# Gated graph attention layer, then two graph attention blocks

A Trainium2 kernel in Tile, and a series of changes to it. Each change is traced through the code, then its result is given.

The kernel handles 64 graphs of 256 nodes in groups of two, so a group has 512 tokens in four tiles of 128. TensorE transposes the activations and projects them into PSUM. VectorE adds `L` or `A` to the scores and takes the row maximum, and ScalarE computes the exponentials with their sums. Five weight matrices and the small vectors stay in `const`, while the rotating tiles come from `data`, `work`, `small` and the eight PSUM banks of `psum`. Tile adds the waits, mainly from the tracked accesses of tiles and from the reuse of slots under one tag. `staggered` traces the scores of one unit before the weighting of the unit in front of it.

## The inputs

The reference program's inputs, by name, type and shape:

~~~text
x: float32 [64, 256, 512]
adj: float32 [64, 256, 256]
L0_gnn_W_q: float32 [512, 512]
L0_gnn_b_q: float32 [512]
L0_gnn_W_k: float32 [512, 512]
L0_gnn_b_k: float32 [512]
L0_gnn_W_v: float32 [512, 512]
L0_gnn_b_v: float32 [512]
L0_gnn_w_g: float32 [1024]
L0_gnn_b_g: float32 []
L1_gnn_W1: float32 [512, 512]
L1_gnn_a_src1: float32 [8, 64]
L1_gnn_a_dst1: float32 [8, 64]
L1_gnn_g1: float32 [512]
L1_gnn_b1: float32 [512]
L1_gnn_W2: float32 [512, 512]
L1_gnn_a_src2: float32 [1, 512]
L1_gnn_a_dst2: float32 [1, 512]
L1_gnn_g2: float32 [512]
L1_gnn_b2: float32 [512]
~~~

## The kernel

This version passes the check below.

~~~python
from contextlib import ExitStack
import concourse.bass as bass
import concourse.tile as tile
from concourse import mybir
from concourse.masks import make_identity
from concourse._compat import with_exitstack
F32 = mybir.dt.float32
AF = mybir.ActivationFunctionType
ALU = mybir.AluOpType
AX = mybir.AxisListType
P = 128
H = 8
LOW = -3.0e38
@with_exitstack
def kernel_body(
    ctx: ExitStack,
    tc: tile.TileContext,
    x: bass.AP,
    adj: bass.AP,
    W_q: bass.AP,
    b_q: bass.AP,
    W_k: bass.AP,
    b_k: bass.AP,
    W_v: bass.AP,
    b_v: bass.AP,
    w_g: bass.AP,
    b_g: bass.AP,
    W1: bass.AP,
    a_src1: bass.AP,
    a_dst1: bass.AP,
    g1: bass.AP,
    b1: bass.AP,
    W2: bass.AP,
    a_src2: bass.AP,
    a_dst2: bass.AP,
    g2: bass.AP,
    b2: bass.AP,
    out: bass.AP,
):
    nc = tc.nc
    B, N, D = x.shape
    KC = D // P
    NT = N // P
    GB = 2
    T = GB * NT
    TOK = T * P
    DH = D // H
    SCALE = 1.0 / 8.0
    assert (N, D, DH) == (256, 512, 64) and B % GB == 0
    const = ctx.enter_context(tc.tile_pool(name="const", bufs=1))
    nc.scalar.preload_act_table_set("natural_log_exp_and_others")
    ident = const.tile([P, P], F32, name="ident")
    make_identity(nc, ident)
    eps0 = const.tile([P, 1], F32, name="eps0")
    nc.gpsimd.memset(eps0, 1e-9)
    mhalf = const.tile([P, 1], F32, name="mhalf")
    nc.gpsimd.memset(mhalf, -0.5)
    sel8 = const.tile([2 * H, H, P], F32, name="sel8")
    nc.gpsimd.memset(sel8, 0.0)
    nc.gpsimd.affine_select(
        out=sel8, in_=sel8, compare_op=ALU.not_equal, fill=1.0, base=-H,
        pattern=[[-1, H], [0, P]], channel_multiplier=1,
    )
    sel1 = const.tile([2, 1, P], F32, name="sel1")
    nc.gpsimd.memset(sel1, 0.0)
    nc.gpsimd.affine_select(
        out=sel1, in_=sel1, compare_op=ALU.not_equal, fill=1.0, base=-1,
        pattern=[[0, 1], [0, P]], channel_multiplier=1,
    )
    def load_weight(name, w):
        t = const.tile([P, KC, D], F32, name=name)
        nc.sync.dma_start(out=t, in_=w.rearrange("(c p) f -> p c f", p=P))
        return t
    def load_columns(name, v):
        t = const.tile([P, KC], F32, name=name)
        with nc.allow_non_contiguous_dma(reason="a vector of 512, once"):
            nc.scalar.dma_start(out=t, in_=v.rearrange("(c p) -> p c", p=P))
        return t
    def load_rows(name, v, pool=const):
        t = pool.tile([P, D], F32, name=name, tag=name)
        nc.scalar.dma_start(out=t, in_=v.partition_broadcast(P))
        return t
    wq = load_weight("wq", W_q)
    bq = load_columns("bq", b_q)
    bk = load_columns("bk", b_k)
    bq8 = const.tile([P, KC], F32, name="bq8")
    nc.vector.tensor_scalar(bq8, bq, SCALE, None, ALU.mult)
    wac = const.tile([P, KC, 2], F32, name="wac")
    with nc.allow_non_contiguous_dma(reason="a vector of 1024, once"):
        for i in range(2):
            nc.scalar.dma_start(
                out=wac[:, :, i], in_=w_g[i * D : (i + 1) * D].rearrange("(c p) -> p c", p=P)
            )
    bg = const.tile([P, 1], F32, name="bg")
    nc.scalar.dma_start(out=bg, in_=b_g.partition_broadcast(P))
    wk = load_weight("wk", W_k)
    wv = load_weight("wv", W_v)
    bv = load_rows("bv", b_v)
    w1 = load_weight("w1", W1)
    w2 = load_weight("w2", W2)
    ln1 = (load_columns("g1c", g1), load_columns("b1c", b1))
    ln2 = (load_columns("g2c", g2), load_columns("b2c", b2))
    def fold(setup, name, w, a_src, a_dst, heads):
        ws = const.tile([P, KC, 2 * heads], F32, name=name)
        for i, a in enumerate((a_src, a_dst)):
            row = load_rows("arow", a.rearrange("h d -> (h d)"), pool=setup)
            for kc in range(KC):
                prod = setup.tile([P, D], F32, name="prod", tag="prod")
                nc.vector.tensor_mul(prod, w[:, kc, :], row)
                nc.vector.tensor_reduce(
                    ws[:, kc, i * heads : (i + 1) * heads],
                    prod.rearrange("p (h d) -> p h d", h=heads),
                    AX.X,
                    ALU.add,
                )
        return ws
    with tc.tile_pool(name="setup", bufs=2) as setup:
        wst1 = fold(setup, "wst1", w1, a_src1, a_dst1, H)
        wst2 = fold(setup, "wst2", w2, a_src2, a_dst2, 1)
    data = ctx.enter_context(tc.tile_pool(name="data", bufs=2))
    work = ctx.enter_context(tc.tile_pool(name="work", bufs=2))
    small = ctx.enter_context(tc.tile_pool(name="small", bufs=4))
    psum = ctx.enter_context(tc.tile_pool(name="psum", bufs=2, space=bass.MemoryType.PSUM))
    def ps(tag):
        return psum.tile([P, 512], F32, name=f"ps_{tag}", tag=tag)
    evac = [0]
    def evacuate(dst, src):
        evac[0] += 1
        if evac[0] % 2:
            nc.vector.tensor_copy(dst, src)
        else:
            nc.scalar.copy(dst, src)
    def transposed(tiles, affine=None):
        xT = data.tile([P, KC, TOK], F32, name="xT", tag="xT")
        for kc in range(KC):
            pt = ps("tr")
            for t in range(T):
                nc.tensor.transpose(
                    pt[:, t * P : (t + 1) * P], tiles[t][:, kc * P : (kc + 1) * P], ident
                )
            if affine is None:
                evacuate(xT[:, kc, :], pt)
            else:
                g, b = affine
                nc.vector.tensor_scalar(
                    xT[:, kc, :], pt, g[:, kc : kc + 1], b[:, kc : kc + 1], ALU.mult, ALU.add
                )
        return xT
    def project(xT, w, t):
        pm = ps("mm")
        for kc in range(KC):
            nc.tensor.matmul(
                pm, xT[:, kc, t * P : (t + 1) * P], w[:, kc, :],
                start=(kc == 0), stop=(kc == KC - 1),
            )
        return pm
    def source_target(xT, ws, heads, bias=None):
        n = 2 * heads
        pm = ps("mm")
        for kc in range(KC):
            nc.tensor.matmul(
                pm[:n, :TOK], ws[:, kc, :], xT[:, kc, :], start=(kc == 0), stop=(kc == KC - 1)
            )
        rows = work.tile([2 * H, TOK], F32, name="rows", tag="rows")
        nc.scalar.copy(rows[:n, :], pm[:n, :TOK])
        pt = ps("tr")
        for t in range(T):
            nc.tensor.transpose(
                pt[:, t * n : (t + 1) * n], rows[:n, t * P : (t + 1) * P], ident[:n, :n]
            )
        cols = work.tile([P, T, 2 * H], F32, name="cols", tag="cols")
        src = pt[:, : T * n].rearrange("p (t n) -> p t n", n=n)
        if bias is None:
            nc.vector.tensor_copy(cols[:, :, :n], src)
        else:
            nc.vector.tensor_scalar(cols[:, :, :n], src, bias, None, ALU.add)
        return rows, cols
    def softmax(E, mx, heads):
        nmx = small.tile([P, H], F32, name="nmx", tag="nmx")
        nc.vector.tensor_scalar(nmx[:, :heads], mx[:, :heads], -1.0, None, ALU.mult)
        sums = small.tile([P, H], F32, name="sums", tag="sums")
        for h in range(heads):
            nc.scalar.activation(
                E[:, h, :], E[:, h, :], AF.Exp,
                bias=nmx[:, h : h + 1], accum_out=sums[:, h : h + 1],
            )
        rinv = small.tile([P, H], F32, name="rinv", tag="rinv")
        nc.vector.reciprocal(rinv[:, :heads], sums[:, :heads])
        return rinv
    def new_scores(heads):
        E = work.tile([P, heads, N], F32, name="E", tag=f"E{heads}", bufs=4)
        mx = small.tile([P, H], F32, name="mx", tag="mx")
        return E, mx
    def add_and_max(E, mx, h, scores, bias):
        nc.vector.tensor_tensor_reduce(
            out=E[:, h, :], in0=scores, in1=bias, scale=1.0, scalar=LOW,
            op0=ALU.add, op1=ALU.max, accum_out=mx[:, h : h + 1],
        )
    def weigh(E, rinv, V, g, heads):
        av = ps("av")
        width = D // heads
        per = 4 // NT
        for h0 in range(0, heads, per):
            hs = range(h0, min(h0 + per, heads))
            pt = ps("tr")
            w = len(hs) * N
            for h in hs:
                for j in range(NT):
                    c = ((h - h0) * NT + j) * P
                    nc.tensor.transpose(pt[:, c : c + P], E[:, h, j * P : (j + 1) * P], ident)
            ET = work.tile([P, 512], F32, name="ET", tag="ET", bufs=4)
            evacuate(ET[:, :w], pt[:, :w])
            for h in hs:
                for j in range(NT):
                    c = ((h - h0) * NT + j) * P
                    nc.tensor.matmul(
                        av[:, h * width : (h + 1) * width],
                        ET[:, c : c + P],
                        V[:, g * NT + j, h * width : (h + 1) * width],
                        start=(j == 0), stop=(j == NT - 1),
                    )
        return av
    def add_heads(X, t, av, rinv):
        o = work.tile([P, D], F32, name="o", tag="o")
        nc.vector.tensor_tensor(
            o.rearrange("p (h d) -> p h d", h=H),
            av.rearrange("p (h d) -> p h d", h=H),
            rinv.unsqueeze(2).to_broadcast([P, H, DH]),
            ALU.mult,
        )
        nc.gpsimd.tensor_tensor(X[:, t, :], X[:, t, :], o, ALU.add)
    def normed(X):
        tiles = []
        for t in range(T):
            st = small.tile([P, 6], F32, name="st", tag="st")
            nc.vector.bn_stats(st, X[:, t, :])
            mv = small.tile([P, 2], F32, name="mv", tag="mv")
            nc.vector.bn_aggr(mv, st)
            var = small.tile([P, 1], F32, name="var", tag="var")
            nc.vector.tensor_scalar(var, mv[:, 1:2], 1e-6, None, ALU.add)
            rstd = small.tile([P, 1], F32, name="rstd", tag="rstd")
            nc.gpsimd.tensor_tensor(rstd, var, mhalf, ALU.pow)
            z = work.tile([P, D], F32, name="z", tag="z", bufs=4)
            nc.vector.tensor_scalar(z, X[:, t, :], mv[:, 0:1], rstd, ALU.subtract, ALU.mult)
            tiles.append(z)
        return tiles
    def staggered(units, first, second):
        before = None
        for u in units:
            state = first(u)
            if before is not None:
                second(*before)
            before = (u, state)
        second(*before)
    def group(gi):
        b0 = gi * GB
        X = data.tile([P, T, D], F32, name="X", tag="X")
        nc.sync.dma_start(out=X, in_=x[b0 : b0 + GB].rearrange("b (i p) d -> p (b i) d", p=P))
        A = data.tile([P, T, N], F32, name="A", tag="A")
        nc.sync.dma_start(out=A, in_=adj[b0 : b0 + GB].rearrange("b (i p) j -> p (b i) j", p=P))
        L = data.tile([P, T, N], F32, name="L", tag="L")
        nc.scalar.activation(L, A, AF.Ln, bias=eps0)
        xT = transposed([X[:, t, :] for t in range(T)])
        rows, cols = source_target(xT, wac, 1, bias=bg)
        pc = ps("mm")
        nc.tensor.matmul(pc, sel1[:, 0, :], rows[:2, :], start=True, stop=True)
        for t in range(T):
            g = t // NT
            nc.vector.scalar_tensor_tensor(
                L[:, t, :], L[:, t, :], cols[:, t, 0:1], pc[:, g * N : (g + 1) * N],
                ALU.add, ALU.add,
            )
        QT = data.tile([P, KC, TOK], F32, name="QT", tag="QT")
        KT = data.tile([P, KC, TOK], F32, name="KT", tag="KT")
        for dst, w, b, s in ((QT, wq, bq8, SCALE), (KT, wk, bk, 1.0)):
            for m in range(KC):
                pm = ps("mm")
                for kc in range(KC):
                    nc.tensor.matmul(
                        pm, w[:, kc, m * P : (m + 1) * P], xT[:, kc, :],
                        start=(kc == 0), stop=(kc == KC - 1),
                    )
                nc.scalar.activation(dst[:, m, :], pm, AF.Identity, bias=b[:, m : m + 1], scale=s)
        V = data.tile([P, T, D], F32, name="V", tag="V")
        for t in range(T):
            nc.vector.tensor_tensor(V[:, t, :], project(xT, wv, t), bv, ALU.add)
        def scores0(t):
            g = t // NT
            E, mx = new_scores(H)
            for q in range(0, H, 4):
                banks = [ps("sc"), ps("sc")]
                for h in range(q, q + 4):
                    lo = (h % 2) * DH
                    c = (h - q) // 2 * N
                    nc.tensor.matmul(
                        banks[h % 2][:, c : c + N],
                        QT[lo : lo + DH, h // 2, t * P : (t + 1) * P],
                        KT[lo : lo + DH, h // 2, g * N : (g + 1) * N],
                        start=True, stop=True,
                    )
                for h in range(q, q + 4):
                    c = (h - q) // 2 * N
                    add_and_max(E, mx, h, banks[h % 2][:, c : c + N], L[:, t, :])
            return E, softmax(E, mx, H)
        def values0(t, state):
            E, rinv = state
            add_heads(X, t, weigh(E, rinv, V, t // NT, H), rinv)
        staggered(range(T), scores0, values0)
        xT = transposed(normed(X), ln1)
        rows, cols = source_target(xT, wst1, H)
        V1 = data.tile([P, T, D], F32, name="V1", tag="V")
        for t in range(T):
            evacuate(V1[:, t, :], project(xT, w1, t))
        def leaky(rows, cols, sel, heads, g):
            got = [new_scores(heads) for _ in range(NT)]
            per = min(heads, 2)
            for h0 in range(0, heads, per):
                sc = ps("sc")
                for h in range(h0, h0 + per):
                    nc.tensor.matmul(
                        sc[:, (h - h0) * N : (h - h0 + 1) * N],
                        sel[:, h, :],
                        rows[: 2 * heads, g * N : (g + 1) * N],
                        start=True, stop=True,
                    )
                for i in range(NT):
                    for h in range(h0, h0 + per):
                        nc.scalar.activation(
                            got[i][0][:, h, :], sc[:, (h - h0) * N : (h - h0 + 1) * N],
                            AF.Identity, bias=cols[:, g * NT + i, h : h + 1],
                        )
            done = []
            for i, (E, mx) in enumerate(got):
                nc.vector.scalar_tensor_tensor(E, E, 0.2, E, ALU.mult, ALU.max)
                for h in range(heads):
                    add_and_max(E, mx, h, E[:, h, :], A[:, g * NT + i, :])
                done.append((E, softmax(E, mx, heads)))
            return done
        def values1(g, state):
            for i, (E, rinv) in enumerate(state):
                add_heads(X, g * NT + i, weigh(E, rinv, V1, g, H), rinv)
        staggered(range(GB), lambda g: leaky(rows, cols, sel8, H, g), values1)
        xT = transposed(normed(X), ln2)
        rows, cols = source_target(xT, wst2, 1)
        V2 = data.tile([P, T, D], F32, name="V2", tag="V")
        for t in range(T):
            evacuate(V2[:, t, :], project(xT, w2, t))
        def values2(g, state):
            for i, (E, rinv) in enumerate(state):
                t = g * NT + i
                av = weigh(E, rinv, V2, g, 1)
                o = work.tile([P, D], F32, name="o", tag="o")
                nc.vector.scalar_tensor_tensor(
                    o, av, rinv[:, 0:1], X[:, t, :], ALU.mult, ALU.add
                )
                nc.sync.dma_start(out=out[b0 + g, i * P : (i + 1) * P, :], in_=o)
        staggered(range(GB), lambda g: leaky(rows, cols, sel1, 1, g), values2)
    for gi in range(B // GB):
        group(gi)
_INS = [
    "x", "adj",
    "L0_gnn_W_q", "L0_gnn_b_q", "L0_gnn_W_k", "L0_gnn_b_k", "L0_gnn_W_v", "L0_gnn_b_v",
    "L0_gnn_w_g", "L0_gnn_b_g",
    "L1_gnn_W1", "L1_gnn_a_src1", "L1_gnn_a_dst1", "L1_gnn_g1", "L1_gnn_b1",
    "L1_gnn_W2", "L1_gnn_a_src2", "L1_gnn_a_dst2", "L1_gnn_g2", "L1_gnn_b2",
]
_OUTS = [((64, 256, 512), "float32")]
def kernel(**inputs):
    import numpy as _np
    import concourse.bacc as _bacc
    import concourse.tile as _tile
    from concourse import mybir as _mybir
    from concourse.bass_utils import run_bass_kernel_spmd as _run
    nc = _bacc.Bacc("TRN2", target_bir_lowering=False, num_devices=1)
    arrays, args = {}, []
    for name in _INS:
        a = _np.asarray(inputs[name])
        a = _np.ascontiguousarray(a.reshape(a.shape or (1,)))
        arrays[f"in_{name}_dram"] = a
        args.append(nc.dram_tensor(f"in_{name}_dram", a.shape, _mybir.dt.from_np(a.dtype), kind="ExternalInput").ap())
    for i, (shape, dtype) in enumerate(_OUTS):
        dt = _mybir.dt.from_np(_np.dtype(dtype))
        args.append(nc.dram_tensor(f"out_{i}_dram", shape, dt, kind="ExternalOutput").ap())
    with _tile.TileContext(nc) as tc:
        kernel_body(tc, *args)
    r = _run(nc, [arrays], core_ids=[0])
    got = tuple(r.results[0][f"out_{i}_dram"] for i in range(len(_OUTS)))
    return got[0]
~~~

## The check

Each version is built for the chip and then run in the instruction-level simulator with its race detector on. The run must end, and the outputs must be finite and agree with the reference within bounds. A version can fail by a data race (a PSUM bank conflict among them), a semaphore race, a deadlock, NaN or inf, wrong values, a read of memory that it has not written, or a refusal by the build. The simulator fills memory that was never written with NaN and refuses most reads of bytes that still belong to an earlier tile. Tile gives a tile its slot at its first write; tiles of one tag take their slots in the order in which the code first writes them, while other ready work may be reordered; a deadlock over slots is found when the kernel is built.

## Change 1, to the kernel above

~~~diff
--- before.py
+++ after.py
@@ -11,6 +11,7 @@
 P = 128
 H = 8
 LOW = -3.0e38
+STEPS = 20
 @with_exitstack
 def kernel_body(
     ctx: ExitStack,
@@ -244,14 +245,6 @@
             nc.vector.tensor_scalar(z, X[:, t, :], mv[:, 0:1], rstd, ALU.subtract, ALU.mult)
             tiles.append(z)
         return tiles
-    def staggered(units, first, second):
-        before = None
-        for u in units:
-            state = first(u)
-            if before is not None:
-                second(*before)
-            before = (u, state)
-        second(*before)
     def group(gi):
         b0 = gi * GB
         X = data.tile([P, T, D], F32, name="X", tag="X")
@@ -261,6 +254,7 @@
         L = data.tile([P, T, N], F32, name="L", tag="L")
         nc.scalar.activation(L, A, AF.Ln, bias=eps0)
         xT = transposed([X[:, t, :] for t in range(T)])
+        yield
         rows, cols = source_target(xT, wac, 1, bias=bg)
         pc = ps("mm")
         nc.tensor.matmul(pc, sel1[:, 0, :], rows[:2, :], start=True, stop=True)
@@ -281,9 +275,11 @@
                         start=(kc == 0), stop=(kc == KC - 1),
                     )
                 nc.scalar.activation(dst[:, m, :], pm, AF.Identity, bias=b[:, m : m + 1], scale=s)
+            yield
         V = data.tile([P, T, D], F32, name="V", tag="V")
         for t in range(T):
             nc.vector.tensor_tensor(V[:, t, :], project(xT, wv, t), bv, ALU.add)
+        yield
         def scores0(t):
             g = t // NT
             E, mx = new_scores(H)
@@ -305,12 +301,20 @@
         def values0(t, state):
             E, rinv = state
             add_heads(X, t, weigh(E, rinv, V, t // NT, H), rinv)
-        staggered(range(T), scores0, values0)
+        state = scores0(0)
+        yield
+        for t in range(T):
+            ahead = scores0(t + 1) if t + 1 < T else None
+            values0(t, state)
+            state = ahead
+            yield
         xT = transposed(normed(X), ln1)
+        yield
         rows, cols = source_target(xT, wst1, H)
         V1 = data.tile([P, T, D], F32, name="V1", tag="V")
         for t in range(T):
             evacuate(V1[:, t, :], project(xT, w1, t))
+        yield
         def leaky(rows, cols, sel, heads, g):
             got = [new_scores(heads) for _ in range(NT)]
             per = min(heads, 2)
@@ -339,12 +343,18 @@
         def values1(g, state):
             for i, (E, rinv) in enumerate(state):
                 add_heads(X, g * NT + i, weigh(E, rinv, V1, g, H), rinv)
-        staggered(range(GB), lambda g: leaky(rows, cols, sel8, H, g), values1)
+        for g in range(GB):
+            state = leaky(rows, cols, sel8, H, g)
+            yield
+            values1(g, state)
+            yield
         xT = transposed(normed(X), ln2)
+        yield
         rows, cols = source_target(xT, wst2, 1)
         V2 = data.tile([P, T, D], F32, name="V2", tag="V")
         for t in range(T):
             evacuate(V2[:, t, :], project(xT, w2, t))
+        yield
         def values2(g, state):
             for i, (E, rinv) in enumerate(state):
                 t = g * NT + i
@@ -354,9 +364,25 @@
                     o, av, rinv[:, 0:1], X[:, t, :], ALU.mult, ALU.add
                 )
                 nc.sync.dma_start(out=out[b0 + g, i * P : (i + 1) * P, :], in_=o)
-        staggered(range(GB), lambda g: leaky(rows, cols, sel1, 1, g), values2)
-    for gi in range(B // GB):
-        group(gi)
+        for g in range(GB):
+            state = leaky(rows, cols, sel1, 1, g)
+            yield
+            values2(g, state)
+            yield
+    running = []
+    started = 0
+    while running or started < B // GB:
+        if started < B // GB and (
+            not running or (len(running) == 1 and running[0][1] >= STEPS // 2)
+        ):
+            running.append([group(started), 0])
+            started += 1
+        for r in list(running):
+            try:
+                next(r[0])
+                r[1] += 1
+            except StopIteration:
+                running.remove(r)
 _INS = [
     "x", "adj",
     "L0_gnn_W_q", "L0_gnn_b_q", "L0_gnn_W_k", "L0_gnn_b_k", "L0_gnn_W_v", "L0_gnn_b_v",
~~~

The change turns `group` into a generator, replaces the `staggered` calls with loops that yield, and adds a driver that steps up to two groups in turn. Two things are to be checked: whether the slots of every shared tag, such as `V`, `xT`, `rows` and `E8`, come free in the order the interleaved first writes need, and whether the driver runs every group to its end.

A group yields 21 times, and `running[0][1] >= STEPS // 2` admits a second only after 10 steps, so the older leads by 10 or 12. `X`, `A`, `L`, `QT` and `KT` have one tile per group and two slots. `V` tiles are first written in steps 4, 11 and 17 and last read in steps 9, 15 and 21. Each takes the slot of its own or an older group's tile already read out; only the first group's first two find fresh slots. `xT` (steps 1-4, 10-11, 16-17) and `rows` (2, 11-14, 17-20) likewise find slots fresh or already read out.

The older group's last `E8` read is in step 15, which list order puts before the younger's step 5. A `rinv` tile is read one step after its write, and the tile four writes back is two or more rounds old. No PSUM tile crosses a yield.

The driver loops while `running or started < B // GB`, with 32 groups. Only `StopIteration` removes one, and the last `out` store precedes the 21st yield. Every group reaches its end.

Verdict: it passes the check.

Result: the version passed the check.

## Change 2, to the kernel above

~~~diff
--- before.py
+++ after.py
@@ -48,6 +48,10 @@
     SCALE = 1.0 / 8.0
     assert (N, D, DH) == (256, 512, 64) and B % GB == 0
     const = ctx.enter_context(tc.tile_pool(name="const", bufs=1))
+    data = ctx.enter_context(tc.tile_pool(name="data", bufs=2))
+    work = ctx.enter_context(tc.tile_pool(name="work", bufs=2))
+    small = ctx.enter_context(tc.tile_pool(name="small", bufs=4))
+    psum = ctx.enter_context(tc.tile_pool(name="psum", bufs=2, space=bass.MemoryType.PSUM))
     nc.scalar.preload_act_table_set("natural_log_exp_and_others")
     ident = const.tile([P, P], F32, name="ident")
     make_identity(nc, ident)
@@ -100,12 +104,12 @@
     w2 = load_weight("w2", W2)
     ln1 = (load_columns("g1c", g1), load_columns("b1c", b1))
     ln2 = (load_columns("g2c", g2), load_columns("b2c", b2))
-    def fold(setup, name, w, a_src, a_dst, heads):
+    def fold(name, w, a_src, a_dst, heads):
         ws = const.tile([P, KC, 2 * heads], F32, name=name)
         for i, a in enumerate((a_src, a_dst)):
-            row = load_rows("arow", a.rearrange("h d -> (h d)"), pool=setup)
+            row = load_rows("arow", a.rearrange("h d -> (h d)"), pool=work)
             for kc in range(KC):
-                prod = setup.tile([P, D], F32, name="prod", tag="prod")
+                prod = work.tile([P, D], F32, name="prod", tag="prod", bufs=1)
                 nc.vector.tensor_mul(prod, w[:, kc, :], row)
                 nc.vector.tensor_reduce(
                     ws[:, kc, i * heads : (i + 1) * heads],
@@ -114,13 +118,8 @@
                     ALU.add,
                 )
         return ws
-    with tc.tile_pool(name="setup", bufs=2) as setup:
-        wst1 = fold(setup, "wst1", w1, a_src1, a_dst1, H)
-        wst2 = fold(setup, "wst2", w2, a_src2, a_dst2, 1)
-    data = ctx.enter_context(tc.tile_pool(name="data", bufs=2))
-    work = ctx.enter_context(tc.tile_pool(name="work", bufs=2))
-    small = ctx.enter_context(tc.tile_pool(name="small", bufs=4))
-    psum = ctx.enter_context(tc.tile_pool(name="psum", bufs=2, space=bass.MemoryType.PSUM))
+    wst1 = fold("wst1", w1, a_src1, a_dst1, H)
+    wst2 = fold("wst2", w2, a_src2, a_dst2, 1)
     def ps(tag):
         return psum.tile([P, 512], F32, name=f"ps_{tag}", tag=tag)
     evac = [0]
~~~

The change opens the main pools before the constants are built, and moves the tiles `arow` and `prod` of `fold` from the scoped `setup` pool into `work`. Two things are to be checked: whether each reuse of the single `prod` slot waits for the `tensor_reduce` that reads it, and whether all pools fit SBUF together with `arow` and `prod` in `work`.

`fold` draws 16 `prod` tiles over its two calls, all for one slot. `nc.vector.tensor_mul` writes each tile and `nc.vector.tensor_reduce` reads it before the code reaches the next `tensor_mul`. A slot passes on only when every access of its earlier tile is done, so each reuse waits for its reader, and no circle arises.

For the space, per partition: in `const` five weights take 40 KiB, `sel8` 4, `bv` 2, `ident` and `sel1` 0.5 each and `wst1` 0.25, which is 47.25 before the short columns. In `data`, five tags of 8 KiB and two of 4 make 48, and two slots make 96. The Trainium skill's page "SBUF — State Buffer" leaves 208 KiB of the 224 after the descriptor scratch, so under 65 KiB remain.

`work` needs `rows` 4, `cols` 0.5, `E8` 32, `E1` 4, `ET` 8, `o` 4 and `z` 8, which is 60.5 KiB. `arow` adds two slots of 2 KiB and `prod` one, 6 KiB more, and the pool stays open to the end. `work` exceeds what remains and cannot be placed.

Verdict: the build refuses it.

Result: the version was refused by the build.

~~~text
ValueError: Not enough space for pool "work" with 66.5 kb per partition, max_allocated=0 in MemoryType.SB. There was 64.21875 kb per partition left
  Pool allocated at kernel.py:52
  line 384, in kernel: kernel_body(tc, *args)
~~~

## Change 3, to the kernel above

~~~diff
--- before.py
+++ after.py
@@ -287,20 +287,17 @@
         def scores0(t):
             g = t // NT
             E, mx = new_scores(H)
-            for q in range(0, H, 4):
-                banks = [ps("sc"), ps("sc")]
-                for h in range(q, q + 4):
-                    lo = (h % 2) * DH
-                    c = (h - q) // 2 * N
+            for hp in range(H // 2):
+                sc = ps("sc")
+                for i in range(2):
                     nc.tensor.matmul(
-                        banks[h % 2][:, c : c + N],
-                        QT[lo : lo + DH, h // 2, t * P : (t + 1) * P],
-                        KT[lo : lo + DH, h // 2, g * N : (g + 1) * N],
+                        sc[:, i * N : (i + 1) * N],
+                        QT[i * DH : (i + 1) * DH, hp, t * P : (t + 1) * P],
+                        KT[i * DH : (i + 1) * DH, hp, g * N : (g + 1) * N],
                         start=True, stop=True,
                     )
-                for h in range(q, q + 4):
-                    c = (h - q) // 2 * N
-                    add_and_max(E, mx, h, banks[h % 2][:, c : c + N], L[:, t, :])
+                for i in range(2):
+                    add_and_max(E, mx, 2 * hp + i, sc[:, i * N : (i + 1) * N], L[:, t, :])
             return E, softmax(E, mx, H)
         def values0(t, state):
             E, rinv = state
~~~

The change makes `scores0` work by head pairs, with both matmuls of a pair writing halves of one `sc` tile instead of separate tiles in `banks`. Two things are to be checked: whether each head's `QT` and `KT` rows meet the matching slice of `E` and `mx`, and whether a pair's matmuls, on different row groups of the array, may write one PSUM bank.

In the new loop head `2 * hp + i` uses chunk `hp` and rows `i * DH : (i + 1) * DH` of `QT` and `KT`. That is `h // 2` and `lo` for `h = 2 * hp + i`, and `add_and_max` gets the same index for `E` and `mx`. The columns `i * N : (i + 1) * N` do not overlap, so the values would meet their heads.

`sc` is one [128, 512] fp32 tile, 2 KiB per partition, which is exactly one PSUM bank. For `i = 0` the operands lie on partitions 0-63, for `i = 1` on 64-127, so the pair uses two row tiles of the array. The two matmuls follow each other in the queue of TensorE, and the first instruction elsewhere that waits for them is `add_and_max`, behind both. Matmuls in different row groups run concurrently, starting about 4 ns apart, so queue order does not keep them apart.

The Trainium skill's page "PSUM — Partial Sum Buffer" says that different row tiles may not access one bank at the same time and that hardware does not arbitrate. With 256 columns each, both write all four quadrants of the bank of `sc` unordered. The chip raises a collision as well.

Verdict: it fails with a data race.

Result: the version failed with a data race.

~~~text
PsumBankConflict: PSUM bank conflict (core 0): PE WRITE(ps_sc_311) and the earlier PE WRITE(ps_sc_311) both use PSUM bank 4, partitions 0-31, and nothing orders them: the earlier instruction is PE instruction #74 and engine PE is only synchronized with PE instructions through #65. PSUM collision: two Tensor Engine matmuls from different row tiles (stationary operands at SBUF partitions 0 and 64, tiling mode 64x128) write the same PSUM bank quadrant (partitions 0-127 and 0-127) without ordering. The PE array runs different row tiles of one tiling mode concurrently; on trn2 this is NRT error 1004 (PSUM_COLLISION) at 4 or more fp32 columns per matmul and silently wrong sums at 1-2 columns. Order the two with a semaphore wait, or put them on different banks. (neuron-cc's scheduler fences such pairs, in a pass concourse does not run; Tile serializes the accesses to each PSUM bank.)
[cut]
~~~

## Change 4, to the kernel above

~~~diff
--- before.py
+++ after.py
@@ -48,6 +48,10 @@
     SCALE = 1.0 / 8.0
     assert (N, D, DH) == (256, 512, 64) and B % GB == 0
     const = ctx.enter_context(tc.tile_pool(name="const", bufs=1))
+    data = ctx.enter_context(tc.tile_pool(name="data", bufs=2))
+    work = ctx.enter_context(tc.tile_pool(name="work", bufs=2))
+    small = ctx.enter_context(tc.tile_pool(name="small", bufs=4))
+    psum = ctx.enter_context(tc.tile_pool(name="psum", bufs=2, space=bass.MemoryType.PSUM))
     nc.scalar.preload_act_table_set("natural_log_exp_and_others")
     ident = const.tile([P, P], F32, name="ident")
     make_identity(nc, ident)
@@ -100,12 +104,12 @@
     w2 = load_weight("w2", W2)
     ln1 = (load_columns("g1c", g1), load_columns("b1c", b1))
     ln2 = (load_columns("g2c", g2), load_columns("b2c", b2))
-    def fold(setup, name, w, a_src, a_dst, heads):
+    def fold(name, w, a_src, a_dst, heads):
         ws = const.tile([P, KC, 2 * heads], F32, name=name)
         for i, a in enumerate((a_src, a_dst)):
-            row = load_rows("arow", a.rearrange("h d -> (h d)"), pool=setup)
+            row = load_rows("arow", a.rearrange("h d -> (h d)"), pool=work)
             for kc in range(KC):
-                prod = setup.tile([P, D], F32, name="prod", tag="prod")
+                prod = work.tile([P, D], F32, name="prod", tag="prod", bufs=1)
                 nc.vector.tensor_mul(prod, w[:, kc, :], row)
                 nc.vector.tensor_reduce(
                     ws[:, kc, i * heads : (i + 1) * heads],
@@ -114,13 +118,8 @@
                     ALU.add,
                 )
         return ws
-    with tc.tile_pool(name="setup", bufs=2) as setup:
-        wst1 = fold(setup, "wst1", w1, a_src1, a_dst1, H)
-        wst2 = fold(setup, "wst2", w2, a_src2, a_dst2, 1)
-    data = ctx.enter_context(tc.tile_pool(name="data", bufs=2))
-    work = ctx.enter_context(tc.tile_pool(name="work", bufs=2))
-    small = ctx.enter_context(tc.tile_pool(name="small", bufs=4))
-    psum = ctx.enter_context(tc.tile_pool(name="psum", bufs=2, space=bass.MemoryType.PSUM))
+    wst1 = fold("wst1", w1, a_src1, a_dst1, H)
+    wst2 = fold("wst2", w2, a_src2, a_dst2, 1)
     def ps(tag):
         return psum.tile([P, 512], F32, name=f"ps_{tag}", tag=tag)
     evac = [0]
@@ -287,20 +286,17 @@
         def scores0(t):
             g = t // NT
             E, mx = new_scores(H)
-            for q in range(0, H, 4):
-                banks = [ps("sc"), ps("sc")]
-                for h in range(q, q + 4):
-                    lo = (h % 2) * DH
-                    c = (h - q) // 2 * N
+            for hp in range(H // 2):
+                sc = ps("sc")
+                for i in range(2):
                     nc.tensor.matmul(
-                        banks[h % 2][:, c : c + N],
-                        QT[lo : lo + DH, h // 2, t * P : (t + 1) * P],
-                        KT[lo : lo + DH, h // 2, g * N : (g + 1) * N],
+                        sc[:, i * N : (i + 1) * N],
+                        QT[i * DH : (i + 1) * DH, hp, t * P : (t + 1) * P],
+                        KT[i * DH : (i + 1) * DH, hp, g * N : (g + 1) * N],
                         start=True, stop=True,
                     )
-                for h in range(q, q + 4):
-                    c = (h - q) // 2 * N
-                    add_and_max(E, mx, h, banks[h % 2][:, c : c + N], L[:, t, :])
+                for i in range(2):
+                    add_and_max(E, mx, 2 * hp + i, sc[:, i * N : (i + 1) * N], L[:, t, :])
             return E, softmax(E, mx, H)
         def values0(t, state):
             E, rinv = state
~~~

The change opens the main pools early, moves `arow` and `prod` from `setup` into `work`, and lets `scores0` write each head pair into one `sc` tile. Two things are to be checked: whether SBUF holds all pools with `arow` and `prod` kept in `work`, and whether a pair's two matmuls, on different row groups, may write the same PSUM bank.

`arow` is now drawn through `load_rows` with `pool=work`, two slots of 2 KiB, and `prod` with `bufs=1`, one slot of 2 KiB. `work` stays open until `kernel_body` ends, so these 6 KiB per partition add to `rows` 4, `cols` 0.5, `E8` 32, `E1` 4, `ET` 8, `o` 4 and `z` 8.

Before it stand `const` and `data`. The weights, `sel8`, `bv`, `ident`, `sel1` and `wst1` take 40 + 4 + 2 + 0.5 + 0.5 + 0.25 KiB, and `data` twice 48. That is 143.25 of the 208 KiB that the Trainium skill's page "SBUF — State Buffer" leaves usable on a partition. The remaining 64.75 do not hold 60.5 + 6, so `work` cannot be placed.

The second place is a fault too. Both matmuls of a pair write the one bank of `sc`, from stationary rows 0-63 and 64-127, and no wait stands between them, although different row tiles of one tiling mode may not write the same quadrant of a bank together. That fault needs running matmuls, whereas pools are placed while the kernel is built, so the missing space is met first.

Verdict: the build refuses it.

Result: the version was refused by the build.

~~~text
ValueError: Not enough space for pool "work" with 66.5 kb per partition, max_allocated=0 in MemoryType.SB. There was 64.21875 kb per partition left
  Pool allocated at kernel.py:52
  line 381, in kernel: kernel_body(tc, *args)
~~~
